# A change to a kernel

A Trainium2 kernel in raw Bass. Each change is traced through the code before it is run; then its result is given, and at the end why.

## The inputs

From the reference program:

~~~python
kernel_name = 'mk_adaln_d1_jaxref_r4_ba4b26'
_drawn_inputs = setup_inputs
def setup_inputs(seed: int=0):
    np.random.seed(seed)
    _w = jnp.asarray
    def _L0_attn_setup():
        import jax, jax.numpy as jnp
        import numpy as np
        NUM_HEADS = 16
        key = jax.random.key(seed)
        k1, k2, k3, k4 = jax.random.split(key, 4)
        B, N, D = (4, 512, 256)
        inputs = jax.random.normal(k1, (B, N, D), dtype=jnp.float32)
        w_in = jax.random.normal(k2, (3 * D, D), dtype=jnp.float32) * D ** (-0.5)
        w_out = jax.random.normal(k3, (D, D), dtype=jnp.float32) * D ** (-0.5)
        b_out = jax.random.normal(k4, (D,), dtype=jnp.float32) * 0.02
        return {'inputs': inputs, 'w_in': w_in, 'w_out': w_out, 'b_out': b_out}
    _L0_attn_in = _L0_attn_setup()
    def _L0_ffn_setup():
        import jax, jax.numpy as jnp
        import numpy as np
        DIM = 256
        def _reference_tuple_inner(x, W_r, W_k, W_v, mu_r, mu_k):
            B, T, C = x.shape
            x_prev = jnp.concatenate([jnp.zeros((B, 1, C), x.dtype), x[:, :-1, :]], axis=1)
            xr = mu_r * x + (1.0 - mu_r) * x_prev
            xk = mu_k * x + (1.0 - mu_k) * x_prev
            r = jax.nn.sigmoid(jnp.einsum('btc,dc->btd', xr, W_r))
            k = jnp.einsum('btc,dc->btd', xk, W_k)
            k_act = jnp.square(jax.nn.relu(k))
            out = r * jnp.einsum('btc,dc->btd', k_act, W_v)
            new_state = x[:, -1, :]
            return (out, new_state)
        key = jax.random.key(seed)
        ks = jax.random.split(key, 6)
        B, T, C = (8, 512, DIM)
        x = jax.random.normal(ks[0], (B, T, C), dtype=jnp.float32)
        s = 1.0 / np.sqrt(C)
        W_r = jax.random.uniform(ks[1], (C, C), jnp.float32, -s, s)
        W_k = jax.random.uniform(ks[2], (C, C), jnp.float32, -s, s)
        W_v = jax.random.uniform(ks[3], (C, C), jnp.float32, -s, s)
        mu_r = jax.random.uniform(ks[4], (C,), jnp.float32)
        mu_k = jax.random.uniform(ks[5], (C,), jnp.float32)
        return {'x': x, 'W_r': W_r, 'W_k': W_k, 'W_v': W_v, 'mu_r': mu_r, 'mu_k': mu_k}
    _L0_ffn_in = _L0_ffn_setup()
    _L0_c = _w((lambda *s: np.random.randn(*s).astype(np.float32) * 0.05)(8, 256))
    _L0_wmod = _w((lambda *s: np.random.randn(*s).astype(np.float32) * 0.05)(256, 6 * 256) * 256 ** (-0.5))
    _d = {'L0_attn_inputs': _L0_attn_in['inputs'], 'L0_attn_w_in': _L0_attn_in['w_in'], 'L0_attn_w_out': _L0_attn_in['w_out'], 'L0_attn_b_out': _L0_attn_in['b_out'], 'L0_ffn_W_r': _L0_ffn_in['W_r'], 'L0_ffn_W_k': _L0_ffn_in['W_k'], 'L0_ffn_W_v': _L0_ffn_in['W_v'], 'L0_ffn_mu_r': _L0_ffn_in['mu_r'], 'L0_ffn_mu_k': _L0_ffn_in['mu_k'], 'L0_c': _L0_c, 'L0_wmod': _L0_wmod}
    _x0 = _d['L0_attn_inputs']
    _d['L0_attn_inputs'] = jax.random.normal(jax.random.fold_in(jax.random.key(seed), 1), (8, 1024, 256), dtype=_x0.dtype)
    del _x0
    return _d
def setup_inputs(seed=0):
    import zlib
    import numpy as np
    out = dict(_drawn_inputs(seed))
    spreads = {}
    factors = {'L0_attn_b_out': 25.454,
     'L0_ffn_W_r': 8.0,
     'L0_ffn_W_k': 3.02,
     'L0_ffn_W_v': 2.769,
     'L0_ffn_mu_r': 8.0,
     'L0_ffn_mu_k': 5.006}
    for name, (base, spread) in spreads.items():
        noise = np.random.default_rng([zlib.crc32(name.encode()), seed]).standard_normal(out[name].shape)
        drawn = base * np.exp(spread * noise) if base else spread * noise
        out[name] = jnp.asarray(drawn.astype(out[name].dtype))
    for name, factor in factors.items():
        out[name] = (out[name] * factor).astype(out[name].dtype)
    return out
~~~

## The kernel

This version passes the check below. Parts that the changes do not touch are left out, as marked.

~~~python
from contextlib import ExitStack
import concourse.bass as bass
from concourse import mybir
F32 = mybir.dt.float32
F32R = mybir.dt.float32r
BF16 = mybir.dt.bfloat16
I32 = mybir.dt.int32
ALU = mybir.AluOpType
ACT = mybir.ActivationFunctionType
AX_X = mybir.AxisListType.X
P = 128
B, N, D, H = 8, 1024, 256, 16
HD = D // H
KC = D // P
NT = N // P
G = 4
HALF = 512
QT = 256
STEPS = 12
# ... lines 20 to 26 left out
ROW_TILE = 64
MAX_AT = ROW_TILE - MROWS
# ... lines 29 to 52 left out
V_STEPS, QK_STEPS, T_STEPS = (0, 1, 3, 9), (4, 5, 7, 8), (3, 5, 7, 9)
BACK_UNITS = ("out", "norm", "recept", "key", "value")
# ... lines 55 to 62 stand in the diff
    def wait(eng, sem, value):
        if not (isinstance(value, int) and value <= 0):
            eng.wait_ge(sem, value)
    with ExitStack() as ctx:
        def sb(name, shape, dt=F32):
            return ctx.enter_context(nc.sbuf_tensor(name, shape, dt))
        def ps(name, shape, dt=F32):
            return ctx.enter_context(nc.psum_tensor(name, shape, dt))
        def sem(name):
            return ctx.enter_context(nc.semaphore(name))
        passed = {name: sem(f"passed_{name}") for name in ("sp", "pool", "dve")}
# ... lines 74 to 80 left out
        dense_ps = ps("dense_ps", [P, 2, QT])
        dense_flat = dense_ps[:].rearrange("p a n -> p (a n)")
        w_hi = sb("w_hi", [P, W_ALL], F32R)
        w_lo = sb("w_lo", [P, W_ALL], F32R)
        ident = sb("ident", [P, P])
        mask_ident = sb("mask_ident", [P, 2, P], BF16)
        mask_fill = sb("mask_fill", [P, 2, P], BF16)
# ... lines 88 to 95 stand in the diff
        k_stack = [sb(f"k_stack{i}", [P, 2, G // 2, HALF], F32R) for i in range(2)]
        q_parts = [sb(f"q_part{i}", [P, N], F32R) for i in range(2)]
        k_parts = [sb(f"k_part{i}", [P, N], F32R) for i in range(2)]
        v_ones = sb("v_ones", [P, NT, H, HD, 2])
# ... lines 100 to 105 left out
        att = sb("att", [P, KC, N])
        sums = [sb(f"sums{i}", [P, G * HALF // 32]) for i in range(2)]
        recips = sb("recips", [P, KC, HALF])
        att_n = sb("att_n", [P, KC, N])
        o_hi = sb("o_hi", [P, KC, QT], F32R)
        o_lo = sb("o_lo", [P, KC, QT], F32R)
        xa = sb("xa", [P, NT, D])
        stats_a = sb("stats_a", [P, 2, 6])
# ... lines 114 to 130 stand in the diff
        mixed = sb("mixed", [P, 2, KC, QT])
        mix_hi = sb("mix_hi", [P, 2, KC, QT], F32R)
        mix_lo = sb("mix_lo", [P, 2, KC, QT], F32R)
        recept = mix_out
        k_relu = h2_diff
        k_sq = sb("k_sq", [P, KC, QT])
        k_hi = sb("k_hi", [P, KC, QT], F32R)
        k_lo = sb("k_lo", [P, KC, QT], F32R)
        xq_tail = [weights[:, 0, i, :].rearrange("p (a d) -> p a d", a=2) for i in range(4)]
        gate_rows = nc.dram_tensor("gate_rows", (B, 3 * D), F32, kind="Internal").ap()
        recip_rows = [nc.dram_tensor(f"recip_rows{i}", (H, HALF), F32, kind="Internal").ap() for i in range(2)]
        w_loaded = sem("w_loaded")
        small_loaded = sem("small_loaded")
# ... lines 144 to 146 left out
        w_hi_done = sem("w_hi_done")
# ... lines 148 to 153 left out
        setup_done = sem("setup_done")
# ... lines 155 to 167 left out
        recip_done = sem("recip_done")
        recip_stored = [sem(f"recip_stored{i}") for i in range(2)]
# ... lines 170 to 180 stand in the diff
        free = {k: sem(f"free_{k}") for k in kinds}
        h_lo_done = sem("h_lo_done")
        part1_done = sem("part1_done")
        gates_att_in = sem("gates_att_in")
        gates_mix_in = sem("gates_mix_in")
# ... lines 186 to 200 stand in the diff
        mixed_done = sem("mixed_done")
        mix_hi_done = sem("mix_hi_done")
        mix_lo_done = sem("mix_lo_done")
        relu_done = sem("relu_done")
        k_hi_done = sem("k_hi_done")
        k_lo_done = sem("k_lo_done")
# ... lines 207 to 213 stand in the diff
        c_silu = gated[:, 0, 64:64 + KC * B]
        gate_val = xn_c[0:B, :, :].rearrange("p a n -> p (a n)")
        gate_abs = mixed[0:B, 0].rearrange("p a n -> p (a n)")
        gate_sgn = mixed[0:B, 1].rearrange("p a n -> p (a n)")
        b_rows = k_relu[0:B, 0, 0:D]
        gate_out = att_n[0:B].rearrange("p k n -> p (k n)")[:, 0:3 * D].rearrange("p (a n) -> p a n", a=3)
        def attends(kind):
            return kind in ("start", "second", "mid", "last")
        def fronts(kind):
            return kind in ("first", "start", "second", "mid")
        def backs(kind):
            return kind in ("second", "mid", "last", "drain")
# ... lines 226 to 229 left out
        def pipeline(eng, body, after_first=None):
# ... lines 231 to 238 left out
            body(B, "drain")
        def timeline(b, kind):
            if kind == "drain":
                for t in range((G - 1) * TAIL_LAG + BACK_END):
                    at = [(b - 1, G - 1, t + STEPS)] + [(b, s, t - TAIL_LAG * s) for s in range(G)]
                    yield 0, t, [(bb, s, u) for bb, s, u in at if 0 <= u < BACK_END]
                return
            for s in range(G):
                for t in range(STEPS):
                    at = []
# ... lines 249 to 266 left out
        def quarters(b, s):
            return b * G + (s - G)
# ... lines 269 to 304 left out
        def residual(bb, s):
            return xq_tail[s] if isinstance(bb, int) and bb == B else xq[s % 2][:]
        block = ctx.enter_context(nc.Block())
        @block.sync
        def _(sp):
            sp.dma_start(c_sb.rearrange("p (k b) -> p k b", k=KC),
# ... lines 311 to 320 stand in the diff
            sp.dma_start(b_rows, b_out.rearrange("(a n) -> a n", a=1).partition_broadcast(B)
                         .rearrange("q a n -> q (a n)")).then_inc(small_loaded, 16)
            def store_gates():
                sp.wait_ge(gates_done, 1)
                sp.dma_start(gate_rows, gate_out.rearrange("p a n -> p (a n)")).then_inc(gate_stored, 16)
                sp.wait_ge(gate_stored, 16)
            def hold(semaphore, value):
                wait_apart(sp, "sp", semaphore, value)
            def fill_stacks(b, s, half, sides):
# ... lines 330 to 333 left out
                for side in sides:
                    stack, parts, which = ((q_stack, q_parts, Q_PARTS), (k_stack, k_parts, K_PARTS))[side]
                    for r, part in enumerate(which):
                        for odd in range(2):
                            at, lo = ROW_TILE * odd + HD * r, 64 * (s % 2) + 32 * odd
# ... lines 339 to 341 left out
            def place_max(stack, half):
                for part in range(MROWS):
                    for odd in range(2):
                        row, lo = ROW_TILE * odd + MAX_AT + part, 8 * (2 * part + odd)
                        sp.dma_start(stack[row:row + 1, half].rearrange("p g n -> p (g n)").bitcast(F32),
                                     max_rows[half][lo:lo + 8, :].bitcast(F32)).then_inc(max_placed[half], 16)
# ... lines 348 to 365 left out
            def load_residual(b, s):
                if isinstance(b, int) and b == B:
                    hold(val_done, val_index(b, 0, 0) - 1)
                    sp.dma_start(xq_tail[s], x_tiles[b - 1, :, 2 * s:2 * s + 2, :]).then_inc(xq_tail_in[s], 16)
                else:
                    hold(out_stored[s % 2], (b * 2 + (s // 2 - 2)) * 16)
# ... lines 372 to 380 stand in the diff
                             ).then_inc(gates_mix_in, 16)
            def body(b, kind):
                for s in range(1 if kind == "drain" else G):
                    if has_rows(kind, s):
# ... lines 385 to 391 stand in the diff
                            load_residual(b, quarter)
                    if has_late(kind, s):
                        if s == 1:
                            hold(att_done, b * 2)
# ... lines 396 to 399 left out
                    if fronts(kind) and attends(kind) and s == 0:
                        hold(xn_a_done, b * 4 + 4)
                        sp.dma_start(xa[:], x_tiles[bass.ds(b + 1, 1)]).then_inc(xa_in, 16)
                    if attends(kind):
                        hold(max_done, unit_index(b, s - 1, MT1) + 1)
                        place_max(q_stack[s % 2], 1)
                    if backs(kind) and s == 0:
                        load_mix_gate(b)
                        spread_recips(b - 1, 1)
                    if attends(kind):
                        if s == 0:
                            hold(att_done, b * 2 - 1)
                        place_values(b, s, 0)
                    if has_rows(kind, s):
                        hold(max_done, unit_index(b, s, MT0) + 1)
                        place_max(q_stack[(s + 1) % 2], 0)
                    if fronts(kind) if s >= 2 else attends(kind):
# ... lines 417 to 420 left out
            for i in range(2):
                sp.wait_ge(out_stored[i], 16 * 2 * (B - 1))
            sp.wait_ge(out_stored_tail, 16 * G)
        @block.gpsimd
        def _(pool):
# ... lines 426 to 443 left out
            def fill_ones():
# ... lines 445 to 455 stand in the diff
                nc.gpsimd.affine_select(out=w, in_=w, compare_op=ALU.is_ge, fill=0.0, base=0,
                                        pattern=[[0, G], [1, P]], channel_multiplier=-1).then_inc(sel_done, 1)
# ... lines 458 to 464 stand in the diff
                    cols = slice(QT * k, QT * (k + 1))
# ... lines 466 to 471 stand in the diff
                xr = residual(b, s)
                if u == 2:
                    pool.wait_ge(o_hi_done, q + 1)
                    nc.gpsimd.tensor_tensor(o_lo[:], att_n[:, :, QT * s:QT * (s + 1)], o_hi[:].bitcast(F32),
                                            ALU.subtract).then_inc(o_lo_done, 1)
                    if tail:
# ... lines 478 to 489 stand in the diff
                    if s == 0:
# ... lines 491 to 494 left out
                    pool.wait_ge(free["norm"], q + 1)
                    nc.gpsimd.tensor_tensor(h2_diff[:], now[:, :, 1:1 + QT], now[:, :, 0:QT],
                                            ALU.subtract).then_inc(diff_done, 1)
                if u == 10:
                    wait(pool, ready["key"], q)
                    for m in range(2):
                        pool.wait_ge(mix_hi_done, q * 2 + (m + 1))
                        nc.gpsimd.tensor_tensor(mix_lo[:, m], mixed[:, m], mix_hi[:, m].bitcast(F32),
                                                ALU.subtract).then_inc(mix_lo_done, 1)
# ... lines 504 to 507 left out
                if u == 15:
                    if s == 0:
                        pool.wait_ge(gates_mix_in, b * 16)
                    pool.wait_ge(free["value"], q + 1)
                    gh = gates_mix[:].rearrange("p (a n) -> p a n", a=1).broadcast_to([P, 2, D])
                    nc.gpsimd.tensor_tensor(mix_out[:], mix_out[:], gh, ALU.mult).then_inc(scaled_done, 1)
                    pool.wait_ge(scaled_done, q + 1)
                    nc.gpsimd.tensor_tensor(xr, xr, mix_out[:], ALU.add).then_inc(out_done, 1)
                    pool.wait_ge(out_done, q + 1)
                    nc.gpsimd.dma_start(out_tiles[bass.ds(b - 1, 1), :, 2 * s:2 * s + 2, :], xr
                                        ).then_inc(out_stored_tail if tail else out_stored[s % 2], 16)
            def body(b, kind):
                for s, t, at in timeline(b, kind):
# ... lines 521 to 526 stand in the diff
        @block.scalar
# ... lines 528 to 535 stand in the diff
                    act.wait_ge(free["qk"], 2 * (half + 1))
                    cols = slice(HALF * half, HALF * (half + 1))
                    for r, part in enumerate(K_PARTS):
                        for odd in range(2):
                            at = ROW_TILE * odd + HD * r
                            nc.scalar.dma_start(k_stack[0][at:at + HD, half].bitcast(F32),
                                                k_parts[part][32 * odd:32 * odd + 32, cols].bitcast(F32)
                                                ).then_inc(stack_filled[0][half], 16)
            def exps(b, s, t, c):
# ... lines 545 to 548 left out
                if c == COL_FIRST[t]:
                    wait(act, val_done, val_index(b, s, t) - 1)
                bank, _ = bank_of(COLS * s + c, COLS * G)
                nc.scalar.activation(weights[:, t % 2, heads[0]:heads[-1] + 1:2, 0:q1 - q0],
                                     col_ps[bank][:, 0:n * (q1 - q0)].rearrange("p (h q) -> p h q", h=n),
                                     ACT.Exp, scale=SCALE).then_inc(exp_done, 1)
            def copy_values(b, s, half):
                act.wait_ge(val_done, val_index(b, s, 12 if half else 4))
                wait(act, att_placed[half], (b * G + s) * 32)
                nc.scalar.activation(val_out[half][:], val_ps[:], ACT.Copy).then_inc(val_copied, 1)
            def front(b, kind, s, t):
# ... lines 560 to 562 left out
                name, k, count = unit
                act.wait_ge(ready[name], count)
                if name == "v":
                    if k == 0:
                        act.wait_ge(ones_done, 1)
                        wait(act, val_done, val_index(b, 0, 0))
                    nc.scalar.activation(v_ones[:, 2 * k:2 * k + 2, :, :, 0],
                                         dense_ps[:].rearrange("p a (h d) -> p a h d", h=H), ACT.Copy
                                         ).then_inc(free["v"], 1)
                if name == "qk":
                    if k % 4 == 0:
                        for i in range(2):
                            for half in range(2):
                                wait(act, stack_filled[i][half], (b * 2 + (1 if s == 0 else 2)) * FILL)
                    side, half = (q_parts, k_parts)[k % 2], k % 4 // 2
# ... lines 578 to 603 stand in the diff
                    wait(act, out_done, q)
                    nc.scalar.activation(recept[:], dense_ps[:], ACT.Tanh, scale=0.5).then_inc(free["recept"], 1)
                if u == 12:
                    act.wait_ge(ready["key"], q + 1)
                    nc.scalar.activation(k_relu[:], dense_ps[:], ACT.Relu).then_inc(free["key"], 1)
            def split(b, s, u):
                q = quarters(b, s)
                if u == 1:
# ... lines 612 to 617 stand in the diff
                        act.wait_ge(mixed_done, q * 2 + (m + 1))
                        nc.scalar.activation(mix_hi[:, m], mixed[:, m], ACT.Copy).then_inc(mix_hi_done, 1)
                if u == 12:
                    act.wait_ge(free["key"], q + 1)
                    wait(act, ready["value"], q)
                    nc.scalar.activation(k_sq[:], k_relu[:], ACT.Square)
                    nc.scalar.activation(k_hi[:], k_relu[:], ACT.Square).then_inc(k_hi_done, 1)
            def body(b, kind):
                for s, t, at in timeline(b, kind):
                    front(b, kind, s, t)
                    for item in at:
                        empty_dense(*item)
                    for c in range(COL_FIRST[t], COL_FIRST[t + 1]) if attends(kind) else ():
                        exps(b, s, t, c)
                    if t == 0 and has_late(kind, s):
                        copy_values(*((b - 1, G - 1) if s == 0 else (b, s - 1)), 1)
                    if t == 4 and attends(kind):
# ... lines 635 to 640 stand in the diff
            dve.wait_ge(tanh_done, 1)
            nc.vector.scalar_tensor_tensor(c_silu, c_tanh, 1.0, c_sb, ALU.add, ALU.mult).then_inc(setup_chain, 1)
            dve.wait_ge(setup_chain, 1)
            nc.vector.tensor_scalar(c_silu, c_silu, 0.5, None, ALU.mult).then_inc(silu_done, 1)
            for i in range(2):
                for odd in range(2):
                    rows = slice(ROW_TILE * odd + 32, ROW_TILE * (odd + 1))
# ... lines 648 to 654 stand in the diff
            mods = mod_t[:].rearrange("p (b i) -> p b i", i=8)
            nc.vector.tensor_copy(mods, col_ps[0][:, 0:8 * B].rearrange("p (i b) -> p b i", b=B)
                                  ).then_inc(setup_chain, 1)
            dve.wait_ge(setup_chain, 2)
            for i in (2, 6):
                last = nc.vector.tensor_scalar(mods[:, :, i:i + 2], mods[:, :, i:i + 2], 1.0, None, ALU.add)
            last.then_inc(setup_done, 1)
            dve.wait_ge(setup_done, 3)
            def gates():
                nc.vector.tensor_scalar(gate_abs, gate_val, -1.0, None, ALU.mult).then_inc(setup_chain, 1)
                nc.vector.tensor_scalar(gate_sgn, gate_val, 0.0, 2.0, ALU.is_ge, ALU.mult).then_inc(setup_chain, 1)
# ... lines 666 to 668 left out
                nc.vector.tensor_scalar(gate_abs, gate_abs, 0.25, None, ALU.max).then_inc(setup_chain, 1)
                nc.vector.tensor_scalar(gate_sgn, gate_sgn, -1.0, None, ALU.add).then_inc(setup_chain, 1)
# ... lines 671 to 677 stand in the diff
                                        ).then_inc(gates_done, 1)
            def maximum(b, s, u):
                at = unit_index(b, s, u)
                bank = row_ps[bank_of(UNITS * ((s + 1) % G) + u, UNITS * G)[0]]
                dve.wait_ge(rows_ready, at + 1)
                if u == MT1 or ORDER[u] == "mt0":
                    half = int(u == MT1)
                    wait(dve, max_placed[half], (b * G + (s + 1)) * PLACED)
# ... lines 686 to 696 left out
            def split_max(b, s, half, upto):
                chain = b * (3 * G) + (3 * (s + 1) + half)
                dve.wait_ge(max_done, upto)
                src = max_a[:, 4 * half:4 * half + 4]
                parts = max_parts[half]
                if half:
                    nc.vector.tensor_tensor(src, src, max_b[:], ALU.max).then_inc(max_chain, 1)
                    chain = chain + 1
                    dve.wait_ge(max_chain, chain)
                hi, lo = (parts[:, 16 * part:16 * part + 16].rearrange("p (g i) -> p i g", g=G)
                          for part in range(MROWS))
                nc.vector.tensor_scalar(hi, src, -1.0, None, ALU.mult).then_inc(max_chain, 1)
# ... lines 709 to 715 stand in the diff
                wait_apart(dve, "dve", stats_done, count)
# ... lines 717 to 743 stand in the diff
                if unit and unit[0] == "qk":
                    _, k, count = unit
                    side, half = (q_parts, k_parts)[k % 2], k % 4 // 2
                    cols = slice(HALF * half, HALF * (half + 1))
                    dve.wait_ge(part1_done, count)
                    nc.vector.tensor_tensor(side[1][:, cols], dense_flat, side[0][:, cols].bitcast(F32),
                                            ALU.subtract).then_inc(free["qk"], 1)
            def reciprocals(b, half):
                dve.wait_ge(att_placed[half], b * (32 * G) + 32 * G)
                nc.vector.reciprocal(sums[half][:], sums[half][:]).then_inc(recip_done, 1)
# ... lines 754 to 764 stand in the diff
                    nc.vector.scalar_tensor_tensor(mix_out[:], recept[:], 1.0, dense_ps[:], ALU.add, ALU.mult
                                                   ).then_inc(free["value"], 1)
            def mix(b, s, u, m):
                q = quarters(b, s)
                if u == 8:
                    if m == 0:
                        dve.wait_ge(diff_done, q + 1)
                        wait(dve, mix_lo_done, q * 2)
                    for c in range(KC):
                        last = nc.vector.scalar_tensor_tensor(
                            mixed[:, m, c, :], h2_diff[:, c, :], mus[:, m, c:c + 1],
                            h2[s % 2][:, c, 0:QT], ALU.mult, ALU.add)
                    last.then_inc(mixed_done, 1)
            def back(b, s, u):
                q = quarters(b, s)
                xr = residual(b, s)
                if u == 0 and s < 2:
                    dve.wait_ge(recip_in[s], b * 32)
                    wait(dve, o_lo_done, quarters(b, 0) - (2 if s == 0 else 0))
# ... lines 784 to 801 stand in the diff
                        gates()
                    early, late = row_groups(t) if has_rows(kind, s) else ([], [])
                    if t == 0 and attends(kind):
# ... lines 805 to 826 left out
        def _(pe):
# ... lines 828 to 839 left out
            pe.wait_ge(setup_done, 3)
# ... lines 841 to 843 left out
            def score_columns(b, s, t, c):
# ... lines 845 to 848 left out
                for i in range(len(pair[0])):
                    for odd, heads in enumerate(pair):
                        bank, ago = bank_of(COLS * s + c + odd, COLS * G)
                        if i == 0:
                            wait(pe, exp_done, exp_index(b, s, c + odd) + (1 - ago))
# ... lines 854 to 860 left out
            def row_bank(b, s, u):
                number, ago = bank_of(UNITS * ((s + 1) % G) + u, UNITS * G)
                wait(pe, max_done, unit_index(b, s, u) + (1 - ago))
# ... lines 864 to 900 left out
            def values(b, s, t):
                q0, q1, j = COL_STEPS[t]
                base = 0 if t < 4 else HALF
                if t in DIAGONAL:
                    pe.wait_ge(sel_done, b * (8 * G) + (8 * s + DIAGONAL.index(t) + 1))
                else:
                    pe.wait_ge(exp_done, exp_index(b, s, COL_FIRST[t + 1]))
                if t in (0, 4):
                    wait(pe, val_copied, b * (2 * G) + (2 * s + t // 4))
                if s == 0 and t in (0, 2, 8, 10):
                    pe.wait_ge(free["v"], b * 4 + {0: 1, 2: 2, 8: 3, 10: 4}[t])
# ... lines 912 to 926 left out
            def qk_unit(chunk, k):
                side, half = k % 2, k // 2
                at = D * side + P * chunk
# ... lines 930 to 944 left out
            def front(unit):
                name, k, count = unit
# ... lines 947 to 951 left out
                if name == "qk":
                    if k == 0:
                        pe.wait_ge(h_lo_done, (count - 1) // 2 + 4)
                    last = qk_unit(k // 4, k % 4)
                if name == "transposed":
                    pe.wait_ge(xn_a_done, count)
                    last = transposes(xn_a)
                last.then_inc(ready[name], 1)
            def back(b, s, u):
                unit = back_unit(b, s, u)
                if not unit:
                    return
# ... lines 964 to 969 stand in the diff
                    last = transposes(xn_c)
                if name == "recept":
                    pe.wait_ge(mix_lo_done, count * 2 - 1)
                    last = tokens_times(mix_hi[:, 0], mix_lo[:, 0], W_R)
                if name == "key":
                    pe.wait_ge(mix_lo_done, count * 2)
                    for m in range(KC):
# ... lines 977 to 979 left out
                if name == "value":
                    pe.wait_ge(k_lo_done, count)
                    last = tokens_times(k_hi[:], k_lo[:], W_F)
                last.then_inc(ready[name], 1)
# ... lines 984 to 989 left out
            def body(b, kind):
                dense = dense_units(b, kind)
                before = [None] if kind == "first" else [dense_units(b - 1, BEFORE[kind])[-1]]
                def claim_dense():
                    if before[0]:
                        pe.wait_ge(free[before[0][2]], before[0][3])
# ... lines 996 to 1044 left out
~~~

## The check

Each version is built for the chip and then run in the instruction-level simulator with its race detector on. The run must end, and the outputs must be finite and agree with the reference within bounds. A version can fail by a data race, a semaphore race, a deadlock, NaN or inf, wrong values, a read of memory that it has not written, or a refusal by the build. The simulator fills memory that was never written with NaN and refuses most reads of bytes that still belong to an earlier tile.

## Change 1, to the kernel above

~~~diff
--- before.py
+++ after.py
@@ -55,8 +55,8 @@
 BACK_STEPS = dict(zip(BACK_UNITS, (2, 6, 10, 11, 13)))
 BACK_END = 16
 TAIL_LAG = 5
-W_QK, W_V, W_O, W_R, W_K, W_F = 0, 1024, 1536, 2048, 2560, 3072
-W_ALL = 3584
+W_QK, W_V, W_R, W_K, W_F, W_O = 0, 1024, 1536, 2048, 2560, 3072
+W_FIXED, W_ALL = 3072, 3584
 def build(nc, x, w_in_t, w_out_t, b_out, w_r_t, w_k_t, w_v_t, mu_r, mu_k, c_t, wmod, out):
     x_tiles = x.rearrange("b (t p) c -> b p t c", p=P)
     out_tiles = out.rearrange("b (t p) c -> b p t c", p=P)
@@ -88,8 +88,7 @@
         mus = sb("mus", [P, 2, KC])
         neg_half = sb("neg_half", [P, 2])
         mod_t = sb("mod_t", [P, B * 8])
-        mod_front = sb("mod_front", [P, 4])
-        mod_back = sb("mod_back", [P, 4])
+        w_out = sb("w_out", [P, KC, D])
         gates_att = sb("gates_att", [P, 2, D])
         gates_mix = sb("gates_mix", [P, D])
         q_stack = [sb(f"q_stack{i}", [P, 2, G // 2, HALF], F32R) for i in range(2)]
@@ -114,17 +113,19 @@
         mv_a = sb("mv_a", [P, 2, 2])
         var_a = sb("var_a", [P, 2])
         rstd_a = sb("rstd_a", [P, 2])
+        shift_a = sb("shift_a", [P, 2])
         xn_a = sb("xn_a", [P, 2, D])
         h_full = sb("h_full", [P, KC, QT])
         h_hi = sb("h_hi", [P, KC, N], F32R)
         h_lo = sb("h_lo", [P, KC, N], F32R)
         xq = [sb(f"xq{i}", [P, 2, D]) for i in range(2)]
-        gated = sb("gated", [P, 2, D])
+        gated = xn_a
         mix_out = sb("mix_out", [P, 2, D])
         stats_c = sb("stats_c", [P, 2, 6])
         mv_c = sb("mv_c", [P, 2, 2])
         var_c = sb("var_c", [P, 2])
         rstd_c = sb("rstd_c", [P, 2])
+        shift_c = sb("shift_c", [P, 2])
         xn_c = sb("xn_c", [P, 2, D])
         h2 = [sb(f"h2_{i}", [P, KC, 1 + QT]) for i in range(2)]
         h2_diff = sb("h2_diff", [P, KC, QT])
@@ -170,11 +171,11 @@
         recip_in = [sem(f"recip_in{i}") for i in range(2)]
         att_done = sem("att_done")
         xa_in = sem("xa_in")
-        mod_a_done = sem("mod_a_done")
         stats_a_done = sem("stats_a_done")
         mv_a_done = sem("mv_a_done")
         var_a_done = sem("var_a_done")
         rstd_a_done = sem("rstd_a_done")
+        shift_a_done = sem("shift_a_done")
         xn_a_done = sem("xn_a_done")
         kinds = ("transposed", "qk", "v") + BACK_UNITS
         ready = {k: sem(f"ready_{k}") for k in kinds}
@@ -186,15 +187,17 @@
         xq_tail_in = [sem(f"xq_tail_in{i}") for i in range(4)]
         out_stored_tail = sem("out_stored_tail")
         xq_in = [sem(f"xq_in{i}") for i in range(2)]
-        mod_c_done = sem("mod_c_done")
         xb_done = sem("xb_done")
         o_hi_done = sem("o_hi_done")
         o_lo_done = sem("o_lo_done")
-        x1_done = sem("x1_done")
+        w_gated = sem("w_gated")
+        w_out_hi_done = sem("w_out_hi_done")
+        w_out_done = sem("w_out_done")
         stats_c_done = sem("stats_c_done")
         mv_c_done = sem("mv_c_done")
         var_c_done = sem("var_c_done")
         rstd_c_done = sem("rstd_c_done")
+        shift_c_done = sem("shift_c_done")
         xn_c_done = sem("xn_c_done")
         prev_col_done = sem("prev_col_done")
         diff_done = sem("diff_done")
@@ -207,7 +210,7 @@
         scaled_done = sem("scaled_done")
         out_done = sem("out_done")
         out_stored = [sem(f"out_stored{i}") for i in range(2)]
-        w_raw = v_ones[:].rearrange("p t h d a -> p (t h d a)")[:, 0:W_ALL]
+        w_raw = v_ones[:].rearrange("p t h d a -> p (t h d a)")[:, 0:W_FIXED]
         wmod_sb = weights[:].rearrange("p a h n -> p (a h n)")[:, 0:KC * 6 * D].rearrange("p (k n) -> p k n", k=KC)
         c_sb = gated[:, 0, 0:KC * B]
         c_tanh = gated[:, 0, 32:32 + KC * B]
@@ -311,10 +314,11 @@
                          c_t.rearrange("(k p) b -> p k b", p=P)).then_inc(cond_loaded, 16)
             sp.dma_start(wmod_sb, wmod.rearrange("(k p) n -> p k n", p=P)).then_inc(cond_loaded, 16)
             sp.dma_start(xa[:], x_tiles[0:1]).then_inc(xa_in, 16)
-            for ap, at, n in ((w_in_t[:, 0:512], W_QK, 512), (w_in_t[:, 512:768], W_V, 256), (w_out_t, W_O, 256),
+            for ap, at, n in ((w_in_t[:, 0:512], W_QK, 512), (w_in_t[:, 512:768], W_V, 256),
                               (w_r_t, W_R, 256), (w_k_t, W_K, 256), (w_v_t, W_F, 256)):
                 sp.dma_start(w_raw[:, at:at + KC * n].rearrange("p (k n) -> p k n", k=KC),
                              ap.rearrange("(k p) n -> p k n", p=P)).then_inc(w_loaded, 16)
+            sp.dma_start(w_out[:], w_out_t.rearrange("(k p) n -> p k n", p=P)).then_inc(small_loaded, 16)
             with nc.allow_non_contiguous_dma("two short columns"):
                 sp.dma_start(mus[:, 0, :], mu_r.rearrange("(k p) -> p k", p=P)).then_inc(small_loaded, 16)
                 sp.dma_start(mus[:, 1, :], mu_k.rearrange("(k p) -> p k", p=P)).then_inc(small_loaded, 16)
@@ -372,9 +376,9 @@
                     sp.dma_start(xq[s % 2][:], x_tiles[bass.ds(b - 1, 1), :, 2 * s:2 * s + 2, :]
                                  ).then_inc(xq_in[s % 2], 16)
             def load_gates(b):
-                hold(x1_done, quarters(b, 0))
+                hold(xb_done, b * G)
                 sp.dma_start(gates_att[:].rearrange("p a n -> p (a n)"),
-                             gate_rows[bass.ds(b - 1, 1), 0:2 * D].partition_broadcast(P)).then_inc(gates_att_in, 16)
+                             gate_rows[b:b + 1, 0:2 * D].partition_broadcast(P)).then_inc(gates_att_in, 16)
             def load_mix_gate(b):
                 hold(out_done, quarters(b, 0))
                 sp.dma_start(gates_mix[:], gate_rows[bass.ds(b - 1, 1), 2 * D:3 * D].partition_broadcast(P)
@@ -385,7 +389,7 @@
                         fill_stacks(b, s + 1, 1, (0,) if kind == "first" else (0, 1))
                         if kind == "first":
                             store_gates()
-                    if backs(kind) and s == 0:
+                    if attends(kind) and s == G - 1:
                         load_gates(b)
                     if backs(kind):
                         for quarter in range(G) if kind == "drain" else [s]:
@@ -445,11 +449,15 @@
                 pool.wait_ge(setup_done, 3)
                 nc.gpsimd.memset(v_ones[:], 1.0).then_inc(ones_done, 1)
                 pool.wait_ge(ones_done, 1)
-            def rstd(var, mv, out_t, mv_done, var_done, rstd_done, count):
+            def rstd(var, mv, out_t, shift, mv_done, var_done, rstd_done, shift_done, xn_done, count):
                 wait_apart(pool, "pool", mv_done, count)
+                wait(pool, xn_done, count - 1)
+                nc.gpsimd.tensor_scalar(shift[:], mv[:, :, 0], -1.0, None, ALU.mult)
                 nc.gpsimd.tensor_scalar(var[:], mv[:, :, 1], EPS, None, ALU.add).then_inc(var_done, 1)
                 pool.wait_ge(var_done, count)
                 nc.gpsimd.tensor_tensor(out_t[:], var[:], neg_half[:], ALU.pow).then_inc(rstd_done, 1)
+                pool.wait_ge(rstd_done, count)
+                nc.gpsimd.tensor_tensor(shift[:], shift[:], out_t[:], ALU.mult).then_inc(shift_done, 1)
             def select(b, s, t):
                 wait_apart(pool, "pool", exp_done, exp_index(b, s, COL_FIRST[t + 1]))
                 w = weights[:, t % 2, :, 0:P]
@@ -458,7 +466,8 @@
             def front(b, kind, s, t):
                 if s == 1 and fronts(kind) and t + 1 in T_STEPS:
                     k = T_STEPS.index(t + 1)
-                    rstd(var_a, mv_a, rstd_a, mv_a_done, var_a_done, rstd_a_done, b * 4 + (4 + k + 1))
+                    rstd(var_a, mv_a, rstd_a, shift_a, mv_a_done, var_a_done, rstd_a_done, shift_a_done, xn_a_done,
+                         b * 4 + (4 + k + 1))
                 unit = front_unit(b, kind, s, t - 2)
                 if unit and unit[0] == "transposed":
                     _, k, count = unit
@@ -466,6 +475,18 @@
                     pool.wait_ge(free["transposed"], count)
                     nc.gpsimd.tensor_tensor(h_lo[:, :, cols], h_full[:], h_hi[:, :, cols].bitcast(F32),
                                             ALU.subtract).then_inc(h_lo_done, 1)
+            def gate_out_weights(b):
+                pool.wait_ge(gates_att_in, (b + 1) * 16)
+                pool.wait_ge(ready["transposed"], b * 4 + (8 if b < B - 1 else 4))
+                wait(pool, w_out_done, b)
+                g = gates_att[:, 0:1, :].broadcast_to([P, KC, D])
+                nc.gpsimd.tensor_tensor(gated[:], w_out[:], g, ALU.mult).then_inc(w_gated, 1)
+                pool.wait_ge(w_gated, b + 1)
+                wait(pool, ready["out"], b * G)
+                hi, lo = (w[:, W_O:W_ALL].rearrange("p (k n) -> p k n", k=KC) for w in (w_hi, w_lo))
+                nc.gpsimd.tensor_copy(hi, gated[:]).then_inc(w_out_hi_done, 1)
+                pool.wait_ge(w_out_hi_done, b + 1)
+                nc.gpsimd.tensor_tensor(lo, gated[:], hi.bitcast(F32), ALU.subtract).then_inc(w_out_done, 1)
             def back(b, s, u):
                 q = quarters(b, s)
                 tail = isinstance(b, int) and b == B
@@ -478,12 +499,11 @@
                         pool.wait_ge(xq_tail_in[s], 16)
                     else:
                         pool.wait_ge(xq_in[s % 2], (b * 2 + (s // 2 - 1)) * 16)
-                    if s == 0:
-                        pool.wait_ge(gates_att_in, b * 16)
                     gb = gates_att[:, 1:2, :].broadcast_to([P, 2, D])
                     nc.gpsimd.tensor_tensor(xr, xr, gb, ALU.add).then_inc(xb_done, 1)
                 if u == 5:
-                    rstd(var_c, mv_c, rstd_c, mv_c_done, var_c_done, rstd_c_done, q + 1)
+                    rstd(var_c, mv_c, rstd_c, shift_c, mv_c_done, var_c_done, rstd_c_done, shift_c_done, xn_c_done,
+                         q + 1)
                 if u == 8:
                     now, before = h2[s % 2], h2[1 - s % 2]
                     wait_apart(pool, "pool", mixed_done, q * 2)
@@ -521,6 +541,8 @@
                     front(b, kind, s, t)
                     for item in at:
                         back(*item)
+                    if t == 4 and s == G - 1 and attends(kind):
+                        gate_out_weights(b)
                     if attends(kind) and t in DIAGONAL:
                         select(b, s, t)
             pipeline(nc.gpsimd, body, fill_ones)
@@ -528,8 +550,8 @@
         def _(act):
             act.wait_ge(cond_loaded, 32)
             nc.scalar.activation(c_tanh, c_sb, ACT.Tanh, scale=0.5).then_inc(tanh_done, 1)
-            act.wait_ge(w_loaded, 96)
-            nc.scalar.activation(w_hi[:], w_raw, ACT.Copy).then_inc(w_hi_done, 1)
+            act.wait_ge(w_loaded, 80)
+            nc.scalar.activation(w_hi[:, 0:W_FIXED], w_raw, ACT.Copy).then_inc(w_hi_done, 1)
             act.wait_ge(setup_done, 3)
             def fill_first_keys():
                 for half in range(2):
@@ -578,26 +600,35 @@
                     nc.scalar.activation(side[0][:, HALF * half:HALF * (half + 1)], dense_flat, ACT.Copy
                                          ).then_inc(part1_done, 1)
                 if name == "transposed":
-                    if k == 0:
-                        act.wait_ge(mod_a_done, b + 2)
                     wait(act, h_lo_done, count - 1)
+                    mod = mod_t[:, 8 * (b + 1):8 * (b + 1) + 4]
                     for c in range(KC):
                         nc.scalar.activation(h_full[:, c, :], dense_ps[:, c, :], ACT.Identity,
-                                             bias=mod_front[:, c:c + 1], scale=mod_front[:, 2 + c:3 + c])
+                                             bias=mod[:, c:c + 1], scale=mod[:, 2 + c:3 + c])
                     for c in range(KC):
                         last = nc.scalar.activation(h_hi[:, c, QT * k:QT * (k + 1)], dense_ps[:, c, :],
-                                                    ACT.Identity, bias=mod_front[:, c:c + 1],
-                                                    scale=mod_front[:, 2 + c:3 + c])
+                                                    ACT.Identity, bias=mod[:, c:c + 1], scale=mod[:, 2 + c:3 + c])
                     last.then_inc(free["transposed"], 1)
+            def normalise(src, rstd, shift, dst, shift_done, done, count):
+                act.wait_ge(shift_done, count)
+                for i in range(2):
+                    last = nc.scalar.activation(dst[:, i, :], src[:, i, :], ACT.Identity, bias=shift[:, i:i + 1],
+                                                scale=rstd[:, i:i + 1])
+                last.then_inc(done, 1)
+            def normalise_next(b, kind, s, t):
+                if s == 1 and fronts(kind) and t + 1 in T_STEPS:
+                    k = T_STEPS.index(t + 1)
+                    count = b * 4 + (4 + k + 1)
+                    wait(act, ready["transposed"], count - 1)
+                    normalise(xa[:, 2 * k:2 * k + 2, :], rstd_a, shift_a, xn_a, shift_a_done, xn_a_done, count)
             def empty_dense(b, s, u):
                 q = quarters(b, s)
                 if u == 7:
                     act.wait_ge(ready["norm"], q + 1)
-                    if s == 0:
-                        act.wait_ge(mod_c_done, b)
+                    mod = mod_t[:, 8 * b - 4:8 * b]
                     for c in range(KC):
                         last = nc.scalar.activation(h2[s % 2][:, c, 1:1 + QT], dense_ps[:, c, :], ACT.Identity,
-                                                    bias=mod_back[:, c:c + 1], scale=mod_back[:, 2 + c:3 + c])
+                                                    bias=mod[:, c:c + 1], scale=mod[:, 2 + c:3 + c])
                     last.then_inc(free["norm"], 1)
                 if u == 11:
                     act.wait_ge(ready["recept"], q + 1)
@@ -612,6 +643,9 @@
                     act.wait_ge(att_done, b * 2 - (1 if s < 2 else 0))
                     wait(act, ready["out"], q)
                     nc.scalar.activation(o_hi[:], att_n[:, :, QT * s:QT * (s + 1)], ACT.Copy).then_inc(o_hi_done, 1)
+                if u == 5:
+                    wait(act, ready["norm"], q)
+                    normalise(residual(b, s), rstd_c, shift_c, xn_c, shift_c_done, xn_c_done, q + 1)
                 if u == 9:
                     wait(act, ready["key"], q)
                     for m in range(2):
@@ -635,6 +669,7 @@
                         copy_values(b, s, 0)
                     for item in at:
                         split(*item)
+                    normalise_next(b, kind, s, t)
             pipeline(nc.scalar, body, fill_first_keys)
         @block.vector
         def _(dve):
@@ -648,7 +683,7 @@
                     nc.vector.memset(k_stack[i][rows].bitcast(F32), 1.0)
                 nc.vector.memset(max_parts[i][:].bitcast(F32), 0.0)
             dve.wait_ge(w_hi_done, 1)
-            nc.vector.tensor_tensor(w_lo[:], w_raw, w_hi[:].bitcast(F32), ALU.subtract).then_inc(setup_done, 1)
+            nc.vector.tensor_tensor(w_lo[:, 0:W_FIXED], w_raw, w_hi[:, 0:W_FIXED].bitcast(F32), ALU.subtract).then_inc(setup_done, 1)
             dve.wait_ge(mod_ready, 1)
             gate_in = dense_flat[0:B, :]
             nc.vector.tensor_copy(gate_val, gate_in).then_inc(setup_done, 1)
@@ -671,7 +706,7 @@
                 dve.wait_ge(setup_chain, 7)
                 nc.vector.tensor_tensor(gate_val, gate_abs, gate_sgn, ALU.mult).then_inc(setup_chain, 1)
                 dve.wait_ge(setup_chain, 8)
-                dve.wait_ge(small_loaded, 48)
+                dve.wait_ge(small_loaded, 64)
                 nc.vector.tensor_copy(gate_out[:, 0, :], gate_val[:, 0:D])
                 nc.vector.tensor_tensor(gate_out[:, 1, :], gate_val[:, 0:D], b_rows, ALU.mult)
                 nc.vector.tensor_scalar(gate_out[:, 2, :], gate_val[:, D:2 * D], 0.5, None, ALU.mult
@@ -709,7 +744,8 @@
                 dve.wait_ge(max_chain, chain + 1)
                 nc.vector.scalar_tensor_tensor(lo, src, -1.0, hi.bitcast(F32), ALU.mult,
                                                ALU.subtract).then_inc(max_split, 1)
-            def layernorm_stats(src, stats, mv, stats_done, mv_done, count):
+            def layernorm_stats(src, stats, mv, stats_done, mv_done, shift_done, count):
+                wait(dve, shift_done, count - 1)
                 for i in range(2):
                     last = nc.vector.bn_stats(stats[:, i, :], src[:, i, :])
                 last.then_inc(stats_done, 1)
@@ -717,27 +753,14 @@
                 for i in range(2):
                     last = nc.vector.bn_aggr(mv[:, i, :], stats[:, i, :])
                 last.then_inc(mv_done, 1)
-            def layernorm_apply(src, mv, rstd, dst, rstd_done, done, count):
-                dve.wait_ge(rstd_done, count)
-                for i in range(2):
-                    last = nc.vector.tensor_scalar(dst[:, i, :], src[:, i, :], mv[:, i, 0:1], rstd[:, i:i + 1],
-                                                   ALU.subtract, ALU.mult)
-                last.then_inc(done, 1)
             def front(b, kind, s, t):
                 if not (s == 1 and fronts(kind)):
                     return
-                if t == 0:
-                    nc.vector.tensor_copy(mod_front[:], mod_t[:, bass.ds(b * 8 + 8, 4)]).then_inc(mod_a_done, 1)
-                if t + 1 in T_STEPS:
-                    k = T_STEPS.index(t + 1)
-                    wait(dve, ready["transposed"], b * 4 + (4 + k))
-                    layernorm_apply(xa[:, 2 * k:2 * k + 2, :], mv_a, rstd_a, xn_a, rstd_a_done, xn_a_done,
-                                    b * 4 + (4 + k + 1))
                 if t + 2 in T_STEPS:
                     k = T_STEPS.index(t + 2)
                     if k == 0:
                         dve.wait_ge(xa_in, b * 16 + 32)
-                    layernorm_stats(xa[:, 2 * k:2 * k + 2, :], stats_a, mv_a, stats_a_done, mv_a_done,
+                    layernorm_stats(xa[:, 2 * k:2 * k + 2, :], stats_a, mv_a, stats_a_done, mv_a_done, shift_a_done,
                                     b * 4 + (4 + k + 1))
             def rest_of_qk(b, kind, s, t):
                 unit = front_unit(b, kind, s, t - 1)
@@ -754,11 +777,10 @@
             def empty_dense(b, s, u):
                 q = quarters(b, s)
                 if u == 3:
+                    xr = residual(b, s)
+                    dve.wait_ge(xb_done, q + 1)
                     dve.wait_ge(ready["out"], q + 1)
-                    if s == 0:
-                        dve.wait_ge(gates_att_in, b * 16)
-                    ga = gates_att[:, 0:1, :].broadcast_to([P, 2, D])
-                    nc.vector.tensor_tensor(gated[:], dense_ps[:], ga, ALU.mult).then_inc(free["out"], 1)
+                    nc.vector.tensor_tensor(xr, xr, dense_ps[:], ALU.add).then_inc(free["out"], 1)
                 if u == 14:
                     dve.wait_ge(ready["value"], q + 1)
                     wait(dve, out_done, q)
@@ -784,18 +806,9 @@
                     cols = slice(HALF * s, HALF * (s + 1))
                     nc.vector.tensor_tensor(att_n[:, :, cols], att[:, :, cols], recips[:], ALU.mult
                                             ).then_inc(att_done, 1)
-                if u == 0 and s == 0:
-                    nc.vector.tensor_copy(mod_back[:], mod_t[:, bass.ds(b * 8 - 4, 4)]).then_inc(mod_c_done, 1)
-                if u == 3:
+                if u == 4:
                     dve.wait_ge(free["out"], q + 1)
-                    dve.wait_ge(xb_done, q + 1)
-                    nc.vector.tensor_tensor(xr, xr, gated[:], ALU.add).then_inc(x1_done, 1)
-                if u == 4:
-                    dve.wait_ge(x1_done, q + 1)
-                    layernorm_stats(xr, stats_c, mv_c, stats_c_done, mv_c_done, q + 1)
-                if u == 5:
-                    wait(dve, ready["norm"], q)
-                    layernorm_apply(xr, mv_c, rstd_c, xn_c, rstd_c_done, xn_c_done, q + 1)
+                    layernorm_stats(xr, stats_c, mv_c, stats_c_done, mv_c_done, shift_c_done, q + 1)
             def body(b, kind):
                 for s, t, at in timeline(b, kind):
                     if kind == "first" and (s, t) == (G - 1, 0):
@@ -964,6 +977,8 @@
                 name, count = unit
                 if name == "out":
                     pe.wait_ge(o_lo_done, count)
+                    if s == 0:
+                        pe.wait_ge(w_out_done, b)
                     last = tokens_times(o_hi[:], o_lo[:], W_O)
                 if name == "norm":
                     pe.wait_ge(xn_c_done, count)
~~~

### Trace

1. Hunks in order.
- Weight columns are renumbered: W_O becomes 3072, W_FIXED is 3072.
- `mod_front` and `mod_back` go; `w_out` [P, KC, D] comes.
- `shift_a` and `shift_c` come; `gated` becomes `xn_a`.
- `mod_a_done`, `mod_c_done` and `x1_done` go. `shift_a_done`, `shift_c_done`, `w_gated`, `w_out_hi_done` and `w_out_done` come.
- `w_raw` shrinks to 3072 columns.
- SP: five weight loads, and `w_out` on `small_loaded`. `load_gates` holds on `xb_done` and moves from s == 0 of `backs` to s == G-1 of `attends`.
- Pool: `rstd` also makes the shift; `gate_out_weights` is new; the `gates_att_in` wait in `back` goes.
- ACT: modulation is read from `mod_t`; `normalise` and `normalise_next` move here from DVE.
- DVE: `w_lo` covers W_FIXED; `small_loaded` 64; a `shift_done` wait enters the stats; the residual add reads PSUM.
- PE: waits for `w_out_done` at s == 0 of "out".

2. Setup weights. The loop over five pieces gives `w_loaded` 5*16 = 80, and ACT waits for 80. W_QK 0..1024, W_V 1024..1536, W_R, W_K and W_F up to 3072 all fit `w_raw`. `small_loaded` gets `w_out`, two `mus` and `b_rows`, which is 64; DVE waits for 64 before `gates_done`. SP stores the gates after that and loads `gates_att` later, so the Pool read of `w_out` behind `gates_att_in` is ordered after its load.

3. Does the alias `gated = xn_a` hurt `c_silu`? Apart from `c_tanh`, ACT writes `xn_a` only after `act.wait_ge(setup_done, 3)`. The third increment follows DVE's `mod_ready` wait, and `mod_ready` belongs to the PE products of `c_silu`. The producing lines are left out, but the printed order closes it.

4. Alias during the pipeline. `gate_out_weights(b)` writes `gated` after `ready["transposed"]` reaches b*4+8, that is, after the PE has read all four chunks of the next batch (4 when b = 7). ACT's next `xn_a` write waits for `shift_a_done`, which Pool raises in the next body, behind its waits for `w_gated` and `w_out_hi_done`. The last reader of `gated`, the `lo` subtract, precedes on the same Pool queue with the same partitions per core. No overlap is seen.

5. Layernorm handshake. Pool waits for `mv` at count, and for `xn_done` at count-1 before rewriting shift and rstd. DVE waits for `shift_done` at count-1 before rewriting stats. ACT waits for `shift_done` at count. The first trip has count 1 and all count-1 waits are skipped. The cycle DVE stats, Pool, ACT, PE runs forward only. The first multiply into `shift` has no increment of its own, but the Pool reread comes after the `rstd_done` wait of a later Pool instruction on the same partitions and cores.

6. Does b as a loop value suit `gate_rows[b:b + 1]`, `8 * (b + 1)` and `b < B - 1`? The pipeline lines are left out, so whether the mid body is unrolled or has a register b is not visible. This stays a build risk, not a finding.

7. The moved hold. In SP's body at each s the order is now:
`if attends(kind) and s == G - 1: load_gates(b)`
then
`if backs(kind): for quarter in ... [s]: load_residual(b, quarter)`.
`load_gates(b)` begins with `hold(xb_done, b * G)`. Who raises `xb_done`? Only Pool's `back` at u == 2, once per quarter, with count q+1 where q = b*4 + s - 4.

8. Trip b = 0 ("start"), s = 3: the hold value is 0. The gates row 0 is loaded and `gates_att_in` becomes 16. Pool waits for 16 in `gate_out_weights(0)`, for `ready["transposed"]` 8, and goes on. `w_out_done` becomes 1.

9. Trip b = 1 ("second"), which both attends and backs. At s = 0, 1, 2 SP issues `load_residual` for quarters 0, 1 and 2. Pool's quarters q = 0, 1, 2 take `xb_done` to 3. PE's "out" at b = 1 waits for `w_out_done` 1, which is met. At s = 3 SP reaches `load_gates(1)` first, and holds for `xb_done` >= 4.

10. What gives the fourth increment? It is quarter s = 3, q = 3. Its Pool code waits: `pool.wait_ge(xq_in[s % 2], (b * 2 + (s // 2 - 1)) * 16)` = (2 + 0)*16 = 32 on `xq_in[1]`. Quarter 1 gave 16. The other 16 comes from `load_residual(1, 3)`, whose DMA is issued by SP after the `for quarter` line, that is, after the hold. So SP waits for Pool's quarter 3 and Pool's quarter 3 waits for a DMA that SP has yet to issue.

11. Could another path break the ring? `quarter` is [s] outside the drain, so no load of quarter 3 comes early. The counts (32 at b = 1, s = 3) match one load per quarter, so a hidden second load would disagree with them. `hold` goes through `wait_apart`, whose body is left out; its name and its use before reloading a buffer make it a blocking wait. The tail form `xq_tail` applies only at b == B. Before the change the hold was `x1_done >= quarters(b, 0)` at s = 0, which asked only for earlier bodies' quarters. The ring therefore closes in the second body.

12. Remaining places. The `mod_t` slice for b = -1 is 0:4 and for the last back at b = 8 it is 60:64, inside B*8 = 64. The DVE add takes one PSUM input and one SBUF input and writes SBUF, which is legal. The back's `mod` 8b-4..8b matches the old `ds(b * 8 - 4, 4)`. The rewrite of the W_O columns waits for `ready["out"]` at b*4, all four quarters of the previous weights. SBUF grows slightly at most: 2 KiB of `w_out` against the 2 KiB of `gated` freed.

13. Weighing. The ring of steps 9 to 11 is independent of schedule: SP stops at b = 1, s = 3, Pool stops at u = 2 of quarter 3, then DVE, PE and ACT run dry. No certain race or wrong value comes before it. The lesser risk is a build refusal over the slices by b. The forecast is a deadlock.

Verdict before the run: it deadlocks (chance of passing: 4 in 100).

### Result

The version deadlocked.

~~~text
DeadlockException: Deadlock detected!
simulate(): machine quiescent with 41 timeline(s) still parked — deadlock:
  core 0 I-15964: parked on SemWait { wait: SyncWait { sync_type: semaphore, id: 129, ant_name: Some("sel_done"), wait_mode: sem_ge_imm, wait_value: Some(59), wait_reg: None }, receive_overhead_ns: 29 }
  core 0 I-2473: parked on SemWait { wait: SyncWait { sync_type: semaphore, id: 173, ant_name: Some("xq_in1"), wait_mode: sem_ge_imm, wait_value: Some(32), wait_reg: None }, receive_overhead_ns: 35 }
~~~

## Trying a fix

Steps 9 to 11 found it: `xq_in1` at 32 is Pool's wait in quarter 3 of b = 1. PE's `sel_done` 59 = 32 + 24 + 3 follows from the stalled Pool. `load_residual(b, 3)` must be issued before `load_gates(b)` holds on `xb_done`.

~~~diff
--- before.py
+++ after.py
@@ -390,9 +390,9 @@
                         if kind == "first":
                             store_gates()
-                    if attends(kind) and s == G - 1:
-                        load_gates(b)
                     if backs(kind):
                         for quarter in range(G) if kind == "drain" else [s]:
                             load_residual(b, quarter)
+                    if attends(kind) and s == G - 1:
+                        load_gates(b)
                     if has_late(kind, s):
                         if s == 1:
~~~

Quarter 3's load now precedes the hold, so Pool can raise `xb_done` to b * 4 at u == 2, and the gates arrive for `gate_out_weights(b)` at t == 4. The hold still protects every read of the old gates. The later `place_max` and `place_values` wait behind it, but nothing printed before that add appears to need them. The left-out PE order and later bodies, now reached for the first time, remain the risk. Chance of passing: 85 in 100.

The patched version passed the check.

The run confirms that the order alone was at fault: all bodies finish with correct outputs; the patched version was not run on a chip. The patch cures the ring and keeps all of change 1. On SP, `place_max(q_stack[s % 2], 1)` and `place_values(b, s, 0)` stand behind the hold, as they already did in change 1. That nothing needs them earlier rested partly on left-out PE lines. No other printed place needs mending.

## Why change 1 failed

The deciding rule comes from the code: a queue that blocks cannot issue the load that would release it. Before the change, the hold stood at s == 0 and asked only for additions of earlier bodies' quarters, whose residual loads SP had already issued. A chip would hang too, since the debugging page of the Trainium skill names unsatisfiable semaphore waits as a cause of hangs. That was not run on hardware.

The trace in hindsight. Steps 9 to 11 decided it, and they hold. Step 11 rested on the left-out body of `wait_apart`, taken as blocking; the deadlock and the passing run agree with that.

Step 6 left open whether slices by b build. The simulator ran to b = 1, s = 3, so the build accepted them. Step 3 rested partly on left-out PE lines.

The deadlock settled the alias and handshake arguments of steps 4 and 5 only up to where the run stopped. The passing run of the patched version carries them through all batches in the simulator.

To carry over. When a load guarded by a semaphore hold is moved on an in-order issuing queue, list what the queue issues after it, in that trip or a later one, and check that none of it is needed for the increment the hold asks for, with the last quarter's count worked out.
